# A change to a kernel

A Trainium2 kernel in raw Bass. Each change is traced through the code before it is run; then its result is given, and at the end why.

## The inputs

From the reference program:

~~~python
kernel_name = 'mk_perceiver_d2_seqx_r2_ca94e5'
~~~

The reference program's inputs, by name, type and shape:

~~~text
x: float32 [16, 64, 512]
ctx_1024: float32 [16, 512, 512]
mask_S2_ik0: int32 [512]
L0_xattn_qkv_w: float32 [1536, 512]
L0_xattn_proj_w: float32 [512, 512]
L0_xattn_proj_b: float32 [512]
L0_attn_Wq: float32 [512, 512]
L0_attn_bq: float32 [512]
L0_attn_Wk: float32 [512, 512]
L0_attn_bk: float32 [512]
L0_attn_Wv: float32 [512, 512]
L0_attn_bv: float32 [512]
L0_attn_Wp: float32 [32, 32]
L0_ffn_k0: bool [1024, 2048]
L0_ffn_k1: bool [2048, 2048]
L0_ffn_k2: bool [2048, 512]
L0_ffn_s0: float32 []
L0_ffn_s1: float32 []
L0_ffn_s2: float32 []
L1_xattn_Wq: float32 [512, 512]
L1_xattn_bq: float32 [512]
L1_xattn_Wk: float32 [512, 512]
L1_xattn_bk: float32 [512]
L1_xattn_Wv: float32 [512, 512]
L1_xattn_bv: float32 [512]
L1_attn_Wq: float32 [512, 1024]
L1_attn_bq: float32 [1024]
L1_attn_Wk: float32 [512, 1024]
L1_attn_bk: float32 [1024]
L1_attn_Wv: float32 [512, 1024]
L1_attn_bv: float32 [1024]
L1_attn_Wo: float32 [1024, 512]
L1_attn_bo: float32 [512]
L1_ffn_clip_x: float32 [1]
L1_ffn_clip_down: float32 [1]
L1_ffn_w_gate: float32 [1408, 512]
L1_ffn_w_up: float32 [1408, 512]
L1_ffn_w_down: float32 [512, 1408]
~~~

## The kernel

This version passes the check below. Parts that the changes do not touch are left out, as marked.

~~~python
from contextlib import ExitStack
import numpy as np
import concourse.bass as bass
from concourse import mybir
F32 = mybir.dt.float32
F32R = mybir.dt.float32r
F16 = mybir.dt.float16
BF16 = mybir.dt.bfloat16
U8 = mybir.dt.uint8
I32 = mybir.dt.int32
ALU = mybir.AluOpType
ACT = mybir.ActivationFunctionType
AX_X = mybir.AxisListType.X
P = 128
D = 512
KC = D // P
BATCH, SEQ = 16, 64
TOKENS = BATCH * SEQ
TILES = TOKENS // P
CTX = 512
MC = CTX // P
LN_EPS = 1e-5
SIGN_SHIFTS = (2.0 ** -4, 2.0 ** -5)
class Core:
    def __init__(self, nc):
        self.nc = nc
        self.sems = []
    def sbuf(self, stack, name, shape, dtype=F32):
        return stack.enter_context(self.nc.sbuf_tensor(name, shape, dtype))
    def psum(self, stack, name, shape, dtype=F32):
        return stack.enter_context(self.nc.psum_tensor(name, shape, dtype))
    def sem(self, stack, name):
        s = self.nc.alloc_semaphore(name)
        self.sems.append(s)
        return s
# ... lines 36 to 38 left out
        self.sems = []
class Front:
    def __init__(self, core, stack, tag):
        sb = lambda n, s, d=F32: core.sbuf(stack, f"{tag}_{n}", s, d)
# ... lines 43 to 45 left out
        self.xT_hi = sb("xT_hi", [P, KC, 2 * P], F32R)
        self.xT_lo = sb("xT_lo", [P, KC, 2 * P], F32R)
        self.stats_ok, self.var_ok, self.rstd_ok, self.xn_ok, self.xT_done, self.xhi_ok, self.xlo_ok = (
            core.sem(stack, f"{tag}_{n}") for n in ("stats_ok", "var_ok", "rstd_ok", "xn_ok", "xT_done", "xhi_ok", "xlo_ok"))
class HeadWeights:
    def __init__(self, core, stack, tag, m_hi, m_lo, wqT, wk_raw, wv_raw, wk_hi, wq_hi, wk_lo, wv_lo, io, scale):
        sb = lambda n, s, d=F32: core.sbuf(stack, f"{tag}_{n}", s, d)
        sem = lambda n: core.sem(stack, f"{tag}_{n}")
        self.core, self.io, self.scale = core, io, scale
        self.wk_raw, self.wv_raw, self.wqT = wk_raw, wv_raw, wqT
        self.wk_hi, self.wq_hi, self.wv_hi = wk_hi[:, :, :], wq_hi[:, :, :], m_hi[:, :, :]
        self.wk_lo, self.wq_lo, self.wv_lo = wk_lo[:, :, :], m_lo[:, :, :], wv_lo[:, :, :]
# ... lines 58 to 73 left out
    def load(self, sp):
        io, rows = self.io, lambda w: w.rearrange("(c p) n -> p c n", p=P)
# ... lines 76 to 103 left out
    def copy_queries(self, act, cs):
        for c in cs:
            act.wait_ge(self.prep_pe, 3 + c)
            act.copy(self.wq_hi[:, c, :], self.core.bank[self.G_BANK[c]][:, :]).then_inc(self.hi_ok, 1)
    def copy_raw(self, act, hi, raw):
        act.wait_ge(self.raw_in, 48)
        act.copy(hi, raw[:, :, :]).then_inc(self.hi_ok, 1)
# ... lines 111 to 120 left out
    def split_queries(self, dve, cs, made):
        for n, c in enumerate(cs):
            dve.wait_ge(self.hi_ok, made + n + 1)
            dve.tensor_tensor(self.wq_lo[:, c, :], self.core.bank[self.G_BANK[c]][:, :], self.wq_hi[:, c, :].bitcast(F32),
                              ALU.subtract).then_inc(self.lo_ok, 1)
    def split_raw(self, dve, lo, raw, hi, made):
# ... lines 127 to 133 stand in the diff
    PT = 2 * P
    with ExitStack() as st:
        sb = lambda n, s, d=F32: core.sbuf(st, f"{tag}_{n}", s, d)
        sem = lambda n: core.sem(st, f"{tag}_{n}")
        far = lambda n, s, d=F32, stack=st: stack.enter_context(nc.sbuf_tensor(f"{tag}_{n}", s, d, side="right"))
        if proj is None:
            with ExitStack() as early:
                vw_sb = far("vw", [P, KC, D], stack=early)
# ... lines 142 to 151 stand in the diff
            bq_sb = far("bq", [P, KC])
            bk_sb = far("bk", [P, KC])
# ... lines 154 to 163 left out
            clipped = [sb(f"clipped{s}", [P, CTX]) for s in range(2)]
            rowc = [sb(f"rowc{s}", [P, 2]) for s in range(2)]
        slot = lambda n, shape, d=F32: [sb(f"{n}{s}", shape, d) for s in range(2)]
        stats, mv, xn, xT_hi, xT_lo = front.stats, front.mv, front.xn, front.xT_hi, front.xT_lo
        qT = sb("qT", [P, KC, PT])
        e_sb = slot("e", [P, CTX])
# ... lines 170 to 177 stand in the diff
        cT, cN = context if context is not None else (slot("cT", [P, 2, KC, CTX]), slot("cN", [P, 2, MC, D]))
        bank = core.bank
        S_BANK = ET_BANK = AT_BANK = [0, 1]
        X_BANK = O_BANK = [2, 3]
        Q_BANK = [4, 5]
        AV_BANK = Y_BANK = [6, 7]
        M_BANK = [4, 5, 6, 7] if biases is None else [0, 1, 4, 5]
# ... lines 185 to 191 left out
        v_in = sem("value_weights_in")
# ... lines 193 to 201 left out
        vsplit = sem("vsplit")
# ... lines 203 to 216 left out
        aT_done = sem("aT_done")
        aT_ok = sem("aT_ok")
# ... lines 219 to 224 stand in the diff
        rows_v = ctx_rows.rearrange("(t b) (c p) d -> t p b c d", b=2, p=P)
        cols_v = ctx_cols.rearrange("(t b) (c p) m -> t p b c m", b=2, p=P)
        n_small = 2 if proj is not None else 3
        n_v = 2 if proj is not None else 1
        @block.sync
        def _(sp):
            if freed is not None:
                sp.wait_ge(*freed["weights"])
            for k in range(KC):
                for dst, src in ((qw_sb, qw), (kw_sb, kw)):
                    sp.dma_start(dst[:, k, :], src[k * P:(k + 1) * P, :]).then_inc(qk_in[k], 16)
                if k == 0 and x is not None:
                    tiles = x.rearrange("(t p) d -> p t d", p=P)
                    sp.dma_start(xres[:, 0:2, :], tiles[:, 0:2, :]).then_inc(first_x_in, 16)
                    sp.dma_start(ident[:, :], identity).then_inc(ident_in, 16)
            sp.dma_start(bias_sb[:, :], out_bias.partition_broadcast(P)).then_inc(small_in, 16)
            if context is not None:
                sp.dma_start(vw_sb[:, :, :], vw.rearrange("(c p) n -> p c n", p=P)).then_inc(v_in, 16)
            if proj is not None:
                sp.dma_start(mask_i[:, :], mask).then_inc(small_in, 16)
            else:
                sp.dma_start(bq_sb[:, :], biases[0]).then_inc(small_in, 16)
                sp.dma_start(bk_sb[:, :], biases[1]).then_inc(small_in, 16)
            if freed is not None:
                sp.wait_ge(*freed["context"])
# ... lines 250 to 254 left out
            if freed is not None:
                sp.wait_ge(*freed["rest"])
# ... lines 257 to 259 left out
            if context is None:
                sp.dma_start(vw_sb[:, :, :], vw.rearrange("(c p) n -> p c n", p=P)).then_inc(v_in, 16)
# ... lines 262 to 279 left out
        def _(pe):
# ... lines 281 to 321 left out
            def turn(i, last):
# ... lines 323 to 365 left out
                if proj is None:
                    for s in range(2):
                        pe.wait_ge(aT_ok, 2 * i + s + 1)
                        pe.wait_ge(vsplit, 2)
                        for n, (l, r) in enumerate(((aT_hi[s], v_hi), (aT_hi[s], v_lo), (aT_lo[s], v_hi))):
                            if n == 2:
                                pe.wait_ge(alo_ok, 2 * i + s + 1)
                            for k in range(KC):
                                mm = pe.matmul(bank[Y_BANK[s]][:, :], l[:, k, :], r[:, k, :],
                                               start=(n == 0 and k == 0), stop=(n == 2 and k == KC - 1))
                        mm.then_inc(y_done, 1)
                else:
                    if last and following is not None:
# ... lines 379 to 398 stand in the diff
            turn(TILES // 2 - 1, True)
        @block.scalar
        def _(act):
            act.preload_act_table(ACT.Exp)
            as_chunks = lambda ps: ps.rearrange("p (k n) -> p k n", k=KC)
            def copy_x(n, s):
                act.wait_ge(xT_done, 2 * n + s + 1)
                act.copy(xT_hi[:, :, s * P:(s + 1) * P], as_chunks(bank[X_BANK[s]][:, :])).then_inc(xhi_ok, 1)
            def copy_queries(n, half):
                act.wait_ge(q_done, 2 * n + half + 1)
                if proj is not None:
                    act.mul(qT[:, 2 * half:2 * half + 2, :], bank[Q_BANK[half]][:, :].rearrange("p (a n) -> p a n", a=2), scale).then_inc(qT_ok, 1)
                else:
                    for a in range(2):
                        c = 2 * half + a
                        ins = act.activation(qT[:, c, :], bank[Q_BANK[half]][:, a * PT:(a + 1) * PT], ACT.Identity,
                                             bias=u_col[:, c:c + 1], scale=scale)
                    ins.then_inc(qT_ok, 1)
            for c in range(KC):
                act.wait_ge(m_done, c + 1)
                act.copy(m_hi[:, c, :], bank[M_BANK[c]][:, :]).then_inc(m_hi_ok, 1)
            for s in range(2):
                copy_x(0, s)
            if proj is None:
                act.wait_ge(dve_prep, 1)
            for half in range(2):
                copy_queries(0, half)
# ... lines 426 to 432 stand in the diff
                    act.activation(e_sb[s][:, :], scores[:, :], ACT.Exp, bias=small[s][:, 0:1],
                                   accum_out=small[s][:, 1:2]).then_inc(e_ok, 1)
                    if s == 0 and (not last or following is not None):
                        for n in range(2):
                            copy_x(i + 1, n)
                    if proj is None:
                        act.wait_ge(eT_done, 2 * i + s + 1)
# ... lines 440 to 446 stand in the diff
                    act.wait_ge(av_done, 2 * i + s + 1)
                    act.wait_ge(rinv_ok, 2 * i + s + 1)
                    act.activation(a_sb[s][:, :], bank[AV_BANK[s]][:, :], ACT.Copy, scale=small[s][:, 2:3]).then_inc(a_ok, 1)
                    if s == 0 and last and following is not None:
# ... lines 451 to 469 stand in the diff
            def layernorm(first, n):
                for s in range(2):
                    dve.bn_stats(stats[:, s, :], xres[:, first + s, :]).then_inc(stats_ok, 1)
                dve.wait_ge(stats_ok, 2 * n + 2)
                dve.memset(core.spare[:, 0:1], 0.0)
                for s in range(2):
                    dve.bn_aggr(mv[:, s, 0:2], stats[:, s, :]).then_inc(var_ok, 1)
                dve.wait_ge(rstd_ok, 2 * n + 2)
                for s in range(2):
                    dve.tensor_scalar(xn[s][:, :], xres[:, first + s, :], mv[:, s, 0:1], mv[:, s, 3:4],
                                      ALU.subtract, ALU.mult).then_inc(xn_ok, 1)
            def split_x(n):
                for s in range(2):
                    dve.wait_ge(xhi_ok, 2 * n + s + 1)
                    at = slice(s * P, (s + 1) * P)
                    dve.tensor_tensor(xT_lo[:, :, at], as_chunks(bank[X_BANK[s]][:, :]), xT_hi[:, :, at].bitcast(F32),
                                      ALU.subtract).then_inc(xlo_ok, 1)
# ... lines 487 to 509 left out
            for c in range(KC):
                dve.wait_ge(m_hi_ok, c + 1)
                dve.tensor_tensor(m_lo[:, c, :], bank[M_BANK[c]][:, :], m_hi[:, c, :].bitcast(F32), ALU.subtract).then_inc(m_lo_ok, 1)
            split_x(0)
            if proj is None:
                dve.wait_ge(rows_done, 1)
                dve.tensor_scalar(w_row[:, :], bank[6][:, :], scale, None, ALU.mult)
                dve.tensor_scalar(u_col[:, :], bank[7][:, 0:KC], scale, None, ALU.mult)
                dve.tensor_scalar(row0[:, :], bank[7][:, KC:KC + 1], scale, None, ALU.mult).then_inc(dve_prep, 1)
                dve.wait_ge(dve_prep, 1)
# ... lines 520 to 530 stand in the diff
                        dve.tensor_scalar(clipped[s][:, :], bank[S_BANK[s]][:, :], rowc[s][:, 1:2], -clip,
                                          ALU.add, ALU.max).then_inc(clip_ok, 1)
                        dve.wait_ge(clip_ok, 4 * i + 2 * s + 1)
                        dve.tensor_scalar(clipped[s][:, :], clipped[s][:, :], clip, None, ALU.min).then_inc(clip_ok, 1)
# ... lines 535 to 539 left out
                    if s == 0 and (not last or following is not None):
                        split_x(i + 1)
                    if s == 0 and last and following is not None:
                        following.scale_square(dve)
                if first and proj is None:
                    dve.wait_ge(vsplit, 1)
                    dve.tensor_tensor(v_lo[:, :, :], vw_sb[:, :, :], v_hi[:, :, :].bitcast(F32), ALU.subtract).then_inc(vsplit, 1)
                for s in range(2):
                    dve.wait_ge(e_ok, 2 * i + s + 1)
                    dve.reciprocal(small[s][:, 2:3], small[s][:, 1:2]).then_inc(rinv_ok, 1)
                    if proj is not None:
                        dve.wait_ge(eT_done, 2 * i + s + 1)
# ... lines 552 to 578 stand in the diff
            def rstd(n):
                pool.wait_ge(var_ok, 2 * n + 2)
                pool.tensor_tensor(mv[:, :, 2], mv[:, :, 1], core.eps[:, 0:1].to_broadcast([P, 2]), ALU.add).then_inc(rstd_ok, 1)
                pool.wait_ge(rstd_ok, 2 * n + 1)
                pool.tensor_tensor(mv[:, :, 3], mv[:, :, 2], core.minus_half[:, 0:1].to_broadcast([P, 2]), ALU.pow).then_inc(rstd_ok, 1)
            if biases is not None:
                pool.wait_ge(small_in, 16 * n_small)
                pool.memset(ones[:, :], 1.0).then_inc(prep, 1)
                for n, (mix, weights, by) in enumerate(((q_mix, qw_sb, bk_sb), (k_mix, kw_sb, bq_sb))):
                    for k in range(KC):
# ... lines 589 to 592 left out
                        pool.tensor_scalar(part[:, :], weights[:, k, :], by[:, k:k + 1], None, ALU.mult).then_inc(mix_ok, 1)
# ... lines 594 to 602 left out
            if x is not None:
                pool.memset(core.minus_half[:, :], -0.5).then_inc(const_ok, 1)
                pool.memset(core.eps[:, :], LN_EPS).then_inc(const_ok, 1)
# ... lines 606 to 620 stand in the diff
    xres, ident = core.xres, core.ident
    HD = D // heads
    PT = 2 * P
# ... lines 624 to 626 left out
    with ExitStack() as st:
        sb = lambda n, s, d=F32: core.sbuf(st, f"{tag}_{n}", s, d)
        sem = lambda n: core.sem(st, f"{tag}_{n}")
        bq_col, bk_col, bk_spread, out_bias, spread = weights.bq_col, weights.bk_col, weights.bk_spread, weights.out_bias, weights.spread
        wk_hi, wq_hi, wv_hi = weights.wk_hi, weights.wq_hi, weights.wv_hi
        wk_lo, wq_lo, wv_lo = weights.wk_lo, weights.wq_lo, weights.wv_lo
        stats, mv, xn, xT_hi, xT_lo = front.stats, front.mv, front.xn, front.xT_hi, front.xT_lo
# ... lines 634 to 645 left out
        scales_in, sgn, out_scale = sign_scales
        s_abs = sb("s_abs", [P, 4])
        bank = core.bank
        K_BANK = [4, 5]
        Q_BANK = [0, 1]
        S_BANK = [[0, 1], [2, 3]]
        F_BANK = [4, 5]
        V_BANK = [6, 7]
# ... lines 654 to 688 left out
        as_chunks = lambda ps: ps.rearrange("p (k n) -> p k n", k=KC)
# ... lines 690 to 696 left out
        def _(pe):
# ... lines 698 to 749 left out
            def turn(i, first, last):
                if first:
                    pe.wait_ge(weights.lo_ok, 2 + KC)
                pe.wait_ge(xhi_ok, 2 * (FIRST + i) + 2)
                pe.wait_ge(xlo_ok, 2 * (FIRST + i) + 2)
                project_transposed(K_BANK, wk_hi, wk_lo, k_done)
                project_transposed(Q_BANK, wq_hi, wq_lo, q_done)
                pe.wait_ge(k0_ok, i + 1)
                pe.wait_ge(q_read, 2 * i + 1)
                scores(0, 0)
                pe.wait_ge(k1_ok, i + 1)
                pe.wait_ge(q_read, 2 * i + 2)
                scores(0, 1)
                if not first:
                    transpose_signs(i - 1)
                if not first:
                    pe.wait_ge(att_ok, 2 * i)
                project_values(0)
                scores(1, 0)
                scores(1, 1)
                project_values(1)
                if not last:
                    pe.wait_ge(e_ok, 4 * i + 2)
                    transpose_x(i + 1)
                if not first:
                    pe.wait_ge(flo_ok, 2 * i)
                transpose_weights(i, 0, 0)
                transpose_weights(i, 0, 1)
                transpose_weights(i, 1, 0)
                attend(i, 0)
                transpose_weights(i, 1, 1)
                attend(i, 1)
# ... lines 782 to 801 left out
            def turn(i, first, last):
                act.wait_ge(k_done, 2 * i + 1)
                for c in range(2):
                    for j in range(4):
                        ins = act.activation(k_diag[:, c, :, j, :],
                                             bank[K_BANK[0]][:, c * PT:(c + 1) * PT].rearrange("p (t n) -> p t n", n=SEQ),
                                             ACT.Identity, bias=bk_spread[:, c, j:j + 1], scale=spread[:, j:j + 1])
                ins.then_inc(k0_ok, 1)
                for g in range(2):
                    act.wait_ge(q_done, 2 * i + g + 1)
                    for a in range(2):
                        c = 2 * g + a
                        ins = act.activation(qT[:, c, :], bank[Q_BANK[g]][:, a * PT:(a + 1) * PT], ACT.Identity,
                                             bias=bq_col[:, c:c + 1])
                    ins.then_inc(q_read, 1)
                exponentials(i, 0, 0)
                exponentials(i, 0, 1)
                if not first:
                    for s in range(2):
                        act.wait_ge(fT_done, 2 * i + s - 1)
                        act.copy(fT_hi[:, :, bass.ts(2 * i + s - 2, P)], as_chunks(bank[F_BANK[s]][:, :])).then_inc(fhi_ok, 1)
                act.wait_ge(v_done, 2 * i + 1)
                if first:
                    act.wait_ge(set_ok, 1)
                for b in range(2):
                    for a in range(2):
                        v_pairs = bank[V_BANK[0]][SEQ * b:SEQ * (b + 1), :].rearrange("p (m a e) -> p m a e", a=2, e=HD)
                        ins = act.copy(v_diag[0][SEQ * a:SEQ * (a + 1), b, :, a, :], v_pairs[:, :, a, :])
                ins.then_inc(v0_ok, 1)
                exponentials(i, 1, 0)
                if not last:
                    copy_x(i + 1)
                exponentials(i, 1, 1)
# ... lines 835 to 953 left out
            def rstd(n):
                pool.wait_ge(var_ok, 2 * (FIRST + n) + 2)
                pool.tensor_tensor(mv[:, :, 2], mv[:, :, 1], core.eps[:, 0:1].to_broadcast([P, 2]), ALU.add).then_inc(rstd_ok, 1)
                pool.wait_ge(rstd_ok, 2 * (FIRST + n) + 1)
                pool.tensor_tensor(mv[:, :, 3], mv[:, :, 2], core.minus_half[:, 0:1].to_broadcast([P, 2]), ALU.pow).then_inc(rstd_ok, 1)
# ... lines 959 to 972 left out
            def turn(i, first, last, again=True):
                if not first:
                    normalise_signs(i - 1, again)
                for s in range(2):
                    pool.wait_ge(xn_ok, 2 * (FIRST + i) + s + 1)
                    pool.tensor_tensor(xres[:, 2 * i + s, :], xres[:, 2 * i + s, :], out_bias[:, :], ALU.add).then_inc(xb_ok, 1)
                if not last:
                    rstd(i + 1)
# ... lines 981 to 985 left out
def rotary_attention(core, tag, heads, wq, wk, wv, bq, bk, bv, scale, mask, rope, wo, bo, ahead):
# ... lines 987 to 989 left out
    F = heads * HD
    NB = F // D
    FC = F // P
    GROUPS = 4
    AB = FC // GROUPS
    PT = 2 * P
    PAIRS = heads // 2
    HB = D // HD
    TURNS = TILES // 2
    with ExitStack() as st:
        sb = lambda n, s, d=F32: core.sbuf(st, f"{tag}_{n}", s, d)
        sem = lambda n: core.sem(st, f"{tag}_{n}")
# ... lines 1002 to 1009 left out
        wq_lo, wk_lo, wv_lo = (w_lo[n] for n in "qkv")
        wo_lo = sb("wo_lo", [P, FC, D], F32R)
        aT_hi = sb("aT_hi", [P, FC, P], F32R)
        aT_lo = sb("aT_lo", [P, FC, P], F32R)
        wq_hi, wk_hi, wv_hi = (sb(f"w{n}_hi", [P, KC, F], F32R) for n in "qkv")
# ... lines 1015 to 1021 left out
        xT_hi = sb("xT_hi", [P, KC, PT], F32R)
        xT_lo = sb("xT_lo", [P, KC, PT], F32R)
# ... lines 1024 to 1038 left out
        bank = core.bank
        S_BANK = [[0, 1], [2, 3]]
        PROJ_BANK = [4, 5, 0, 1]
        PT_BANK = [4, 5]
        V_BANK = [[6, 7], [0, 1]]
        AV_BANK = [6, 7]
        AT_BANK = [[0, 1], [4, 5]]
# ... lines 1046 to 1077 left out
        aT_ok = sem("aT_ok")
        alo_ok = sem("alo_ok")
# ... lines 1080 to 1083 left out
        block = st.enter_context(nc.Block())
# ... lines 1085 to 1098 left out
        as_chunks = lambda ps: ps.rearrange("p (k n) -> p k n", k=4)
# ... lines 1100 to 1224 left out
        def _(act):
# ... lines 1226 to 1239 left out
            def turn(i, first):
                for m, (done, read, col, by) in enumerate(((k_done, k_read, bk_col, 1.0), (q_done, q_read, bq_col, scale))):
                    for g in range(GROUPS):
                        act.wait_ge(done, GROUPS * i + g + 1)
                        if 4 * m + g > 0:
                            act.wait_ge(prod_ok, 8 * i + 4 * m + g)
                        for a in range(2):
                            c = g + GROUPS * a
                            ins = act.activation(pair[:, a, :], bank[PROJ_BANK[g]][:, a * PT:(a + 1) * PT], ACT.Identity,
                                                 bias=col[:, c:c + 1], scale=by)
                        ins.then_inc(read, 1)
                        if first and g % 2 == 1:
                            split_piece((2 + m) * NB + g // 2)
                def copy_weights(s):
                    for n in range(2):
                        act.wait_ge(pT_done, 4 * i + 2 * s + n + 1)
                        act.copy(pT[n][:, :, :], as_chunks(bank[PT_BANK[n]][:, :])).then_inc(pT_ok, 1)
                def copy_outputs(s):
                    act.wait_ge(aT_done, 2 * i + s + 1)
                    for n in range(NB):
                        act.copy(aT_hi[:, 4 * n:4 * n + 4, :], as_chunks(bank[AT_BANK[s][n]][:, :])).then_inc(aT_ok, 1)
                for s in range(2):
                    for n in range(2):
                        act.wait_ge(max_ok, 4 * i + 2 * s + n + 1)
                        for j in range(8):
                            h = 8 * n + j
                            ins = act.activation(e_sb[n][:, j * SEQ:(j + 1) * SEQ], bank[S_BANK[s][n]][:, j * SEQ:(j + 1) * SEQ], ACT.Exp,
                                                 bias=nmax[s][:, h:h + 1], accum_out=total[s][:, h:h + 1])
                        ins.then_inc(e_ok, 1)
                    copy_weights(s)
                copy_x(i + 1)
                copy_outputs(0)
                copy_outputs(1)
# ... lines 1273 to 1276 left out
        def _(dve):
            def layernorm(first, n):
                for s in range(2):
                    dve.bn_stats(stats[:, s, :], xres[:, first + s, :]).then_inc(stats_ok, 1)
                dve.wait_ge(stats_ok, 2 * n + 2)
                dve.memset(core.spare[:, 0:1], 0.0)
                for s in range(2):
                    dve.bn_aggr(mv[:, s, 0:2], stats[:, s, :]).then_inc(var_ok, 1)
                dve.wait_ge(rstd_ok, 2 * n + 2)
                for s in range(2):
                    dve.tensor_scalar(xn[s][:, :], xres[:, first + s, :], mv[:, s, 0:1], mv[:, s, 3:4],
                                      ALU.subtract, ALU.mult).then_inc(xn_ok, 1)
# ... lines 1289 to 1308 left out
            def copy_values(i, s, banks=range(NB)):
                for n in banks:
                    dve.wait_ge(v_done, NB * (2 * i + s) + n + 1)
                    for b in range(2):
                        for a in range(2):
                            half = slice(SEQ * b, SEQ * (b + 1))
                            pairs = lambda ap: ap.rearrange("p (m a e) -> p m a e", a=2, e=HD)[:, :, a, :]
                            dst = v_diag[SEQ * a:SEQ * (a + 1), b, n * HB // 2:(n + 1) * HB // 2, a, :]
                            ins = dve.tensor_tensor(dst, pairs(bank[V_BANK[s][n]][half, :]), pairs(bv_row[half, n * D:(n + 1) * D]), ALU.add)
# ... lines 1318 to 1333 left out
            def split_outputs(i, s):
                for n in range(NB):
                    dve.wait_ge(aT_ok, NB * (2 * i + s) + n + 1)
                    ins = dve.tensor_tensor(aT_lo[:, 4 * n:4 * n + 4, :], as_chunks(bank[AT_BANK[s][n]][:, :]),
# ... lines 1338 to 1343 left out
            def turn(i, first):
# ... lines 1345 to 1347 left out
                def spread_keys(s, g):
                    if 4 * s + g >= 2:
                        dve.wait_ge(s_done, 8 * i + 4 * s + g - 1)
                    for a in range(AB):
                        ins = dve.tensor_tensor(
# ... lines 1353 to 1356 left out
                for n in range(2 * GROUPS):
# ... lines 1358 to 1365 left out
                    for t in range(2):
                        ins = dve.tensor_tensor(flat(prods[t]), flat(pair[:, :, :]), table(t), ALU.mult)
# ... lines 1368 to 1402 left out
        def _(pool):
            def rstd(n):
                pool.wait_ge(var_ok, 2 * n + 2)
                pool.tensor_tensor(mv[:, :, 2], mv[:, :, 1], core.eps[:, 0:1].to_broadcast([P, 2]), ALU.add).then_inc(rstd_ok, 1)
                pool.wait_ge(rstd_ok, 2 * n + 1)
                pool.tensor_tensor(mv[:, :, 3], mv[:, :, 2], core.minus_half[:, 0:1].to_broadcast([P, 2]), ALU.pow).then_inc(rstd_ok, 1)
            rstd(0)
            pool.memset(v_diag[:, :, :, :, :], 0.0).then_inc(set_ok, 1)
            pool.wait_ge(small_in, 16 * n_small)
            with pool.Fori(0, TURNS) as i:
# ... lines 1413 to 1415 left out
                for n in range(2 * GROUPS):
                    dst = (kT if n < GROUPS else qT)[:, n % GROUPS, :, :]
                    pool.wait_ge(prod_ok, 8 * i + n + 1)
# ... lines 1419 to 1425 stand in the diff
    HC = H // P
    HALVES = 2
    HT = TOKENS // HALVES
    RAW = KC
    with ExitStack() as st:
        sb = lambda n, s, d=F32: core.sbuf(st, f"{tag}_{n}", s, d)
        sem = lambda n: core.sem(st, f"{tag}_{n}")
        w1_sb = sb("w1", [P, HC, HC, P], BF16)
        w2_sb = sb("w2", [P, HC, D], BF16)
        raw = [bits[:, n, :] for n in range(RAW)]
        a_hi = sb("a_hi", [P, HC, HT], F16)
        a_lo = sb("a_lo", [P, HC, HT], F16)
        with ExitStack() as early:
# ... lines 1439 to 1444 left out
        rstd = sb("rstd", [P, 2])
# ... lines 1446 to 1533 left out
        def _(dve):
# ... lines 1535 to 1540 left out
            def split_last():
                for s in range(2):
                    dve.wait_ge(xhi_ok, s + 1)
                    at = slice((TILES - 2 + s) * P, (TILES - 1 + s) * P)
                    dve.tensor_tensor(xT_lo[:, :, at], x_bank[s][:, :].rearrange("p (k n) -> p k n", k=KC), xT_hi[:, :, at],
                                      ALU.subtract).then_inc(xlo_ok, 1)
            for half in range(HALVES):
                for layer in range(2):
# ... lines 1549 to 1552 left out
                    with dve.Fori(0, HC // 2) as i:
                        for s in range(2):
# ... lines 1555 to 1557 left out
                            dve.tensor_tensor(lo[:, 2 * i + s, :], act32[s][:, :], hi[:, 2 * i + s, :], ALU.subtract).then_inc(hlo_ok, 1)
# ... lines 1559 to 1565 left out
        def _(pool):
# ... lines 1567 to 1572 left out
            pool.tensor_tensor(rstd[:, :], var[:, :], core.minus_half[:, 0:1].to_broadcast([P, 2]), ALU.pow).then_inc(rstd_ok, 1)
            for f in range(HC):
                if f < 4:
                    pool.wait_ge(h_done, 4 * f + 3)
                else:
                    pool.wait_ge(h_done, HC + f - 3)
# ... lines 1579 to 1584 stand in the diff
                pool.tensor_scalar(w2_sb[:, k * n:k * n + k, :], raw[n].rearrange("p (k f) -> p k f", k=k), 2.0, -1.0,
                                   ALU.mult, ALU.add).then_inc(w2_ok, 1)
        return {"weights": (h_done, 3 * HC), "context": (h_done, 4 * HC), "rest": (y_read, TILES + 2)}
def quantized_ffn(core, tag, w_gate, w_up, w_down, clips, out):
    nc = core.nc
    xres, ident = core.xres, core.ident
    I = w_gate.shape[0]
# ... lines 1592 to 1597 left out
    with ExitStack() as st:
        sb = lambda n, s, d=F32: core.sbuf(st, f"{tag}_{n}", s, d)
        sem = lambda n: core.sem(st, f"{tag}_{n}")
        with ExitStack() as early:
            xn = core.sbuf(early, f"{tag}_xn", [P, TILES, D])
# ... lines 1603 to 1619 left out
        rstd = sb("rstd", [P, TILES])
# ... lines 1621 to 1674 left out
        block = st.enter_context(nc.Block())
# ... lines 1676 to 1796 left out
        def _(dve):
# ... lines 1798 to 1887 left out
            for t in range(TILES):
                at = slice(t * P, (t + 1) * P)
                dve.wait_ge(hr_a, t + 1)
                dve.tensor_scalar(inner_q[:, :, at], inner[:, :, at], ROUND - QMAX - 1.0, ROUND, ALU.max, ALU.subtract).then_inc(hr_b, 1)
# ... lines 1892 to 1898 left out
        def _(pool):
            pool.wait_ge(var_ok, TILES + 1)
            pool.tensor_tensor(rstd[:, :], var[:, :], expo[:, :], ALU.pow).then_inc(rstd_ok, 1)
# ... lines 1902 to 1911 left out
def program(nc, io):
    with ExitStack() as stack:
        core = Core(nc)
        core.xres = core.sbuf(stack, "xres", [P, TILES, D])
        core.ident = core.sbuf(stack, "ident", [P, P])
        core.minus_half = core.sbuf(stack, "minus_half", [P, 1])
        core.eps = core.sbuf(stack, "eps", [P, 1])
        core.stats = core.sbuf(stack, "stats", [P, TILES, 6])
        core.spare = core.sbuf(stack, "spare", [P, 8])
        core.bank = [core.psum(stack, f"bank{n}", [P, D]) for n in range(8)]
        core.identity_b = io["identity_b"]
        core.spread = io["spread"]
        rows = lambda w: w.rearrange("(c p) n -> p c n", p=P)
        sign_stack = ExitStack()
        phases = ExitStack()
        with ExitStack() as queries_weights:
# ... lines 1928 to 1942 stand in the diff
            sign_inputs = tuple(sign_stack.enter_context(nc.sbuf_tensor(f"f0_{n}", [P, KC, TOKENS], F16, side="right"))
                                for n in ("xT_hi", "xT_lo"))
            sgn, out_scale, scales_in = (sign_stack.enter_context(nc.sbuf_tensor(f"f0_{n}", [P, width], F32, side="right"))
                                         for n, width in (("sgn", 2), ("out_scale", 1), ("scales_in", 3)))
# ... lines 1947 to 1953 stand in the diff
        with ExitStack() as st:
            left = lambda n, s, d=F32: core.sbuf(st, f"x1_{n}", s, d)
            context = [[left(f"{n}{s}", [P, 2, KC, CTX]) for s in range(2)] for n in ("cT", "cN")]
            right = lambda stack, n, s, d=F32: stack.enter_context(nc.sbuf_tensor(f"x1_{n}", s, d, side="right"))
            with ExitStack() as early:
                qw, kw = (right(early, n, [P, KC, D]) for n in ("qw", "kw"))
            outputs = [[right(st, f"{n}{s}", [P, KC, P], F32R) for s in range(2)] for n in ("aT_hi", "aT_lo")]
# ... lines 1961 to 1963 left out
            cross_attention(core, block, "x1", front, qw, kw, m_hi, m_lo, io["ctx_rows"], io["ctx_cols"], io["x1_qw"], io["x1_kw"],
                            io["x1_vw"], io["x1_vb"], float(1.0 / np.sqrt(D).astype(np.float32)), biases=(io["x1_qb"], io["x1_kb"]),
                            clip=100.0, ahead=[(rows(io[f"s1_w{n}"]), on_chip[n][:, :, :]) for n in "kq"], context=context, outputs=outputs, freed=freed)
# ... lines 1967 to 1972 left out
def layout(inp):
# ... lines 1974 to 1983 left out
    io = {
# ... lines 1985 to 2021 left out
OUT = "out_0_dram"
def kernel(**inputs):
# ... lines 2024 to 2027 left out
    io = {n: nc.dram_tensor(f"in_{n}_dram", a.shape, mybir.dt.from_np(a.dtype), kind="ExternalInput").ap() for n, a in arrays.items()}
    io["out"] = nc.dram_tensor(OUT, (TOKENS, D), F32, kind="ExternalOutput").ap()
# ... lines 2030 to 2032 left out
~~~

## The check

Each version is built for the chip and then run in the instruction-level simulator with its race detector on. The run must end, and the outputs must be finite and agree with the reference within bounds. A version can fail by a data race, a semaphore race, a deadlock, NaN or inf, wrong values, a read of memory that it has not written, or a refusal by the build. The simulator fills memory that was never written with NaN and refuses most reads of bytes that still belong to an earlier tile.

## Change 1, to the kernel above

~~~diff
--- before.py
+++ after.py
@@ -127,7 +127,7 @@
         dve.wait_ge(self.hi_ok, made)
         dve.tensor_tensor(lo, raw[:, :, :], hi.bitcast(F32), ALU.subtract).then_inc(self.lo_ok, 1)
 def cross_attention(core, block, tag, front, qw_sb, kw_sb, m_hi, m_lo, ctx_rows, ctx_cols, qw, kw, vw, out_bias, scale, mask=None, proj=None,
-                    biases=None, clip=None, ahead=(), x=None, identity=None, following=None, context=None, outputs=None, freed=None):
+                    biases=None, clip=None, ahead=(), x=None, identity=None, following=None, spare_weights=None, context=None, outputs=None, freed=None):
     nc = core.nc
     xres, ident = core.xres, core.ident
     HALF = D // 2
@@ -142,10 +142,12 @@
             v_lo = far("v_lo", [P, KC, D], F32R)
             v_hi = sb("v_hi", [P, KC, D], F32R)
         else:
-            vw_sb = sb("vw", [P, KC, D])
+            with ExitStack() as early:
+                vw_sb, proj_sb = (core.sbuf(early, f"{tag}_{n}", [P, KC, D]) for n in ("vw", "proj"))
+            v_lo, p_lo = (sb(n, [P, KC, D], F32R) for n in ("v_lo", "p_lo"))
+            v_hi, p_hi = spare_weights
         bias_sb = (sb if proj is not None else far)("bias", [P, D])
         if proj is not None:
-            proj_sb = sb("proj", [P, KC, D])
             mask_i = sb("mask_i", [P, MC], I32)
             mask_sb = sb("mask", [P, MC])
         else:
@@ -170,8 +172,11 @@
         eT = slot("eT", [P, MC, P])
         a_sb = slot("a", [P, D])
         if proj is not None:
-            aT = slot("aT", [P, KC, P])
-            o_sb = slot("o", [P, 2, HALF])
+            aT_hi = slot("aT_hi", [P, KC, P], F32R)
+            aT_lo = slot("aT_lo", [P, KC, P], F32R)
+            o_sb = slot("o", [P, KC, 2, SEQ])
+            o_hi = slot("o_hi", [P, KC, 2 * SEQ], F32R)
+            o_lo = slot("o_lo", [P, KC, 2 * SEQ], F32R)
         else:
             aT_hi, aT_lo = outputs
         small = slot("small", [P, 4])
@@ -219,6 +224,9 @@
         alo_ok = sem("alo_ok")
         o_done = sem("o_done")
         o_ok = sem("o_ok")
+        v_lo_ok = sem("value_lo_ok")
+        ohi_ok = sem("o_hi_ok")
+        olo_ok = sem("o_lo_ok")
         y_done = sem("y_done")
         xb_ok = sem("xb_ok")
         x_ok = sem("x_ok")
@@ -379,20 +387,23 @@
                         pe.wait_ge(xlo_ok, 2 * i + 4)
                     for s in range(2):
                         pe.wait_ge(aT_ok, 2 * i + s + 1)
-                        pe.wait_ge(v_in, 16 * n_v)
-                        for b in range(2):
+                        pe.wait_ge(v_lo_ok, 1)
+                        for n, (l, r) in enumerate(((aT_hi[s], v_hi), (aT_hi[s], v_lo), (aT_lo[s], v_hi))):
+                            if n == 2:
+                                pe.wait_ge(alo_ok, 2 * i + s + 1)
                             for k in range(KC):
-                                for h in range(2):
-                                    mm = pe.matmul(bank[O_BANK[s]][SEQ * h:SEQ * (h + 1), b * HALF:(b + 1) * HALF],
-                                                   aT[s][:, k, SEQ * b:SEQ * (b + 1)], vw_sb[:, k, h * HALF:(h + 1) * HALF],
-                                                   start=(k == 0), stop=(k == KC - 1))
+                                mm = pe.matmul(bank[O_BANK[s]][:, :], l[:, k, :], r[:, k, :],
+                                               start=(n == 0 and k == 0), stop=(n == 2 and k == KC - 1))
                         mm.then_inc(o_done, 1)
                     for s in range(2):
-                        pe.wait_ge(o_ok, 2 * i + s + 1)
-                        for k in range(KC):
-                            for b in range(2):
-                                mm = pe.matmul(bank[Y_BANK[s]][SEQ * b:SEQ * (b + 1), :], o_sb[s][:, b, SEQ * k:SEQ * (k + 1)],
-                                               proj_sb[:, k, :], start=(k == 0), stop=(k == KC - 1))
+                        pe.wait_ge(ohi_ok, 2 * i + s + 1)
+                        pe.wait_ge(v_lo_ok, 2)
+                        for n, (l, r) in enumerate(((o_hi[s], p_hi), (o_hi[s], p_lo), (o_lo[s], p_hi))):
+                            if n == 2:
+                                pe.wait_ge(olo_ok, 2 * i + s + 1)
+                            for k in range(KC):
+                                mm = pe.matmul(bank[Y_BANK[s]][:, :], l[:, k, :], r[:, k, :],
+                                               start=(n == 0 and k == 0), stop=(n == 2 and k == KC - 1))
                         mm.then_inc(y_done, 1)
             with pe.Fori(0, TILES // 2 - 1) as i:
                 turn(i, False)
@@ -426,7 +437,7 @@
             if proj is None:
                 act.wait_ge(v_in, 16 * n_v)
                 act.copy(v_hi[:, :, :], vw_sb[:, :, :]).then_inc(vsplit, 1)
-            def turn(i, last):
+            def turn(i, last, first=False):
                 for s in range(2):
                     act.wait_ge(max_ok, 2 * i + s + 1)
                     scores = bank[S_BANK[s]] if proj is not None else clipped[s]
@@ -440,7 +451,10 @@
                         act.copy(eT[s][:, :, :], as_chunks(bank[ET_BANK[s]][:, :])).then_inc(eT_ok, 1)
                 if not last:
                     copy_queries(i + 1, 0)
-                elif following is not None:
+                if first and proj is not None:
+                    act.wait_ge(v_in, 16 * n_v)
+                    act.copy(v_hi[:, :, :], vw_sb[:, :, :]).then_inc(vsplit, 1)
+                if last and following is not None:
                     following.copy_queries(act, (0, 1))
                     following.copy_raw(act, following.wk_hi, following.wk_raw)
                 for s in range(2):
@@ -451,19 +465,23 @@
                         following.copy_queries(act, (2, 3))
                 for s in range(2):
                     act.wait_ge(aT_done, 2 * i + s + 1)
-                    dst = aT[s] if proj is not None else aT_hi[s]
-                    act.copy(dst[:, :, :], as_chunks(bank[AT_BANK[s]][:, :])).then_inc(aT_ok, 1)
+                    act.copy(aT_hi[s][:, :, :], as_chunks(bank[AT_BANK[s]][:, :])).then_inc(aT_ok, 1)
                     if s == 0 and not last:
                         copy_queries(i + 1, 1)
+                if first and proj is not None:
+                    act.copy(p_hi[:, :, :], proj_sb[:, :, :]).then_inc(vsplit, 1)
                 if proj is not None:
                     for s in range(2):
                         act.wait_ge(o_done, 2 * i + s + 1)
-                        act.copy(o_sb[s][:, :, :], bank[O_BANK[s]][:, :].rearrange("p (b n) -> p b n", b=2)).then_inc(o_ok, 1)
+                        for h in range(2):
+                            for b in range(2):
+                                ins = act.copy(o_sb[s][SEQ * h:SEQ * (h + 1), :, b, :],
+                                               bank[O_BANK[s]][SEQ * b:SEQ * (b + 1), h * HALF:(h + 1) * HALF].rearrange("p (k n) -> p k n", k=KC))
+                        ins.then_inc(o_ok, 1)
                         if s == 0 and last and following is not None:
                             following.copy_raw(act, following.wv_hi, following.wv_raw)
-            with act.Fori(0, TILES // 2 - 1) as i:
-                turn(i, False)
-            turn(TILES // 2 - 1, True)
+            for i in range(TILES // 2):
+                turn(i, i == TILES // 2 - 1, first=i == 0)
         @block.vector
         def _(dve):
             as_chunks = lambda ps: ps.rearrange("p (k n) -> p k n", k=KC)
@@ -520,11 +538,8 @@
                 row_constants(0)
             if x is not None:
                 dve.wait_ge(rest_x_in, 16)
+            layernorm(2, 1)
             def turn(i, last, first=False):
-                if not last:
-                    layernorm(2 * i + 2, i + 1)
-                elif following is not None:
-                    layernorm(0, i + 1)
                 for s in range(2):
                     if proj is None:
                         dve.wait_ge(s_done, 2 * i + s + 1)
@@ -552,27 +567,43 @@
                         dve.tensor_tensor(eT[s][:, :, :], as_chunks(bank[ET_BANK[s]][:, :]),
                                           mask_sb[:, :].rearrange("p (k o) -> p k o", o=1).to_broadcast([P, MC, P]),
                                           ALU.mult).then_inc(eT_ok, 1)
+                if first and proj is not None:
+                    dve.wait_ge(vsplit, 1)
+                    dve.tensor_tensor(v_lo[:, :, :], vw_sb[:, :, :], v_hi[:, :, :].bitcast(F32), ALU.subtract).then_inc(v_lo_ok, 1)
                 if last and following is not None:
                     following.keep_bias(dve)
                     following.split_queries(dve, (0, 1), 0)
                     following.split_raw(dve, following.wk_lo, following.wk_raw, following.wk_hi, 3)
                     following.split_queries(dve, (2, 3), 3)
-                    following.split_raw(dve, following.wv_lo, following.wv_raw, following.wv_hi, 6)
                 if proj is None:
                     if not last:
                         row_constants(i + 1)
+                for s in range(2):
+                    dve.wait_ge(aT_ok, 2 * i + s + 1)
+                    dve.tensor_tensor(aT_lo[s][:, :, :], as_chunks(bank[AT_BANK[s]][:, :]),
+                                      aT_hi[s][:, :, :].bitcast(F32), ALU.subtract).then_inc(alo_ok, 1)
+                if first and proj is not None:
+                    dve.wait_ge(vsplit, 2)
+                    dve.tensor_tensor(p_lo[:, :, :], proj_sb[:, :, :], p_hi[:, :, :].bitcast(F32), ALU.subtract).then_inc(v_lo_ok, 1)
+                if proj is not None:
                     for s in range(2):
-                        dve.wait_ge(aT_ok, 2 * i + s + 1)
-                        dve.tensor_tensor(aT_lo[s][:, :, :], as_chunks(bank[AT_BANK[s]][:, :]),
-                                          aT_hi[s][:, :, :].bitcast(F32), ALU.subtract).then_inc(alo_ok, 1)
+                        dve.wait_ge(o_ok, 2 * i + s + 1)
+                        rows = o_sb[s][:, :, :, :].rearrange("p k b n -> p k (b n)")
+                        dve.tensor_copy(o_hi[s][:, :, :], rows).then_inc(ohi_ok, 1)
+                        dve.wait_ge(ohi_ok, 2 * i + s + 1)
+                        dve.tensor_tensor(o_lo[s][:, :, :], rows, o_hi[s][:, :, :].bitcast(F32), ALU.subtract).then_inc(olo_ok, 1)
+                if last and following is not None:
+                    following.split_raw(dve, following.wv_lo, following.wv_raw, following.wv_hi, 6)
+                if i + 2 < TILES // 2:
+                    layernorm(2 * i + 4, i + 2)
+                elif following is not None and not last:
+                    layernorm(0, i + 2)
                 for s in range(2):
                     dve.wait_ge(y_done, 2 * i + s + 1)
                     dve.wait_ge(xb_ok, 2 * i + s + 1)
                     dve.tensor_tensor(xres[:, 2 * i + s, :], bank[Y_BANK[s]][:, :], xres[:, 2 * i + s, :], ALU.add).then_inc(x_ok, 1)
-            turn(0, False, first=True)
-            with dve.Fori(1, TILES // 2 - 1) as i:
-                turn(i, False)
-            turn(TILES // 2 - 1, True)
+            for i in range(TILES // 2):
+                turn(i, i == TILES // 2 - 1, first=i == 0)
             dve.wait_ge(x_ok, TILES + 2)
         @block.gpsimd
         def _(pool):
@@ -606,15 +637,15 @@
                 pool.wait_ge(const_ok, 2)
             rstd(0)
             pool.wait_ge(small_in, 16 * n_small)
+            rstd(1)
             def turn(i, last):
-                if not last or following is not None:
-                    rstd(i + 1)
                 for s in range(2):
                     pool.wait_ge(xn_ok, 2 * i + s + 1)
                     pool.tensor_tensor(xres[:, 2 * i + s, :], xres[:, 2 * i + s, :], bias_sb[:, :], ALU.add).then_inc(xb_ok, 1)
-            with pool.Fori(0, TILES // 2 - 1) as i:
-                turn(i, False)
-            turn(TILES // 2 - 1, True)
+                if i + 2 < TILES // 2 or (following is not None and not last):
+                    rstd(i + 2)
+            for i in range(TILES // 2):
+                turn(i, i == TILES // 2 - 1)
         return x_ok
 def head_attention(core, block, tag, heads, front, weights, x_done, sign_weights, sign_inputs, sign_scales):
     nc = core.nc
@@ -1419,7 +1450,7 @@
                     pool.tensor_tensor(dst[:, 0, :], prods[0][:, 0, :], prods[1][:, 1, :], ALU.subtract)
                     pool.tensor_tensor(dst[:, 1, :], prods[1][:, 0, :], prods[0][:, 1, :], ALU.add).then_inc(rope_ok, 1)
                 rstd(i + 1)
-def sign_mlp(core, block, tag, w0_sb, bits, xT_hi, xT_lo, w1, w2, sgn, out_scale, bits_read):
+def sign_mlp(core, block, tag, w0_sb, bits, xT_hi, xT_lo, w1, w2, sgn, out_scale, bits_read, finished):
     nc = core.nc
     xres, ident = core.xres, core.ident
     H = w1.shape[0] * P
@@ -1579,6 +1610,7 @@
                 pool.wait_ge(raw_in[f % RAW], 16 * (f // RAW + 1))
                 pool.tensor_scalar(w1_sb[:, f, :, :], raw[f % RAW].rearrange("p (k f) -> p k f", k=HC), 2.0, -1.0,
                                    ALU.mult, ALU.add).then_inc(w1_ok, 1)
+            nc.clear_and_free_semaphores(finished)
             for n in range(W2_RAW):
                 pool.wait_ge(raw_in[n], 16 * (HC // RAW + 1))
                 k = H // D
@@ -1928,15 +1960,22 @@
             shared = lambda n, s, d=F32: core.sbuf(queries_weights, n, s, d)
             wqT = shared("s0_wqT", [P, KC, D])
             with ExitStack() as early:
-                qw, kw, wk_raw, wv_raw = (core.sbuf(early, n, [P, KC, D]) for n in ("x0_qw", "x0_kw", "s0_wk_raw", "s0_wv_raw"))
+                cT0 = core.sbuf(early, "x0_cT0", [P, 2, KC, CTX])
+                wk_raw, wv_raw, qw, kw = (core.sbuf(early, n, [P, KC, D]) for n in ("s0_wk_raw", "s0_wv_raw", "x0_qw", "x0_kw"))
             wk_hi, wq_hi, wk_lo, wv_lo = (shared(f"s0_{n}", [P, KC, D], F32R) for n in ("wk_hi", "wq_hi", "wk_lo", "wv_lo"))
+            spare_weights = [shared(f"x0_{n}", [P, KC, D], F32R) for n in ("v_hi", "p_hi")]
             m_hi, m_lo = (shared(f"x0_{n}", [P, KC, D], F32R) for n in ("m_hi", "m_lo"))
             front = Front(core, queries_weights, "x0")
             weights = HeadWeights(core, queries_weights, "s0", m_hi, m_lo, wqT, wk_raw, wv_raw, wk_hi, wq_hi, wk_lo, wv_lo, io, 32 ** -0.5)
+            context_stack = ExitStack()
+            context = [[cT0, core.sbuf(context_stack, "x0_cT1", [P, 2, KC, CTX])],
+                       [core.sbuf(context_stack, f"x0_cN{s}", [P, 2, MC, D]) for s in range(2)]]
             block = phases.enter_context(nc.Block())
             x_done = cross_attention(core, block, "x0", front, qw, kw, m_hi, m_lo, io["ctx_rows"], io["ctx_cols"],
                                      io["x0_qw"], io["x0_kw"], io["x0_vw"], io["x0_pb"], (D // 8) ** -0.5, mask=io["mask"],
-                                     proj=io["x0_pw"], x=io["x"], identity=io["identity"], following=weights)
+                                     proj=io["x0_pw"], x=io["x"], identity=io["identity"], following=weights, spare_weights=spare_weights,
+                                     context=context)
+            context_stack.close()
             hidden = io["f0_w0"].shape[3]
             w0, upper = (sign_stack.enter_context(nc.sbuf_tensor(f"f0_{n}", [P, KC, hidden], dtype, side="right"))
                          for n, dtype in (("w0", BF16), ("upper_bits", U8)))
@@ -1947,7 +1986,8 @@
             lower = queries_weights.enter_context(nc.sbuf_tensor("f0_lower_bits", [P, KC, hidden], U8, side="right"))
             bits_read = head_attention(core, block, "s0", 16, front, weights, x_done, (io["f0_w0"], upper, lower, w0, io["f0_scales"]),
                                        sign_inputs, (scales_in, sgn, out_scale))
-        freed = sign_mlp(core, block, "f0", w0, upper, *sign_inputs, io["f0_w1"], io["f0_w2"], sgn, out_scale, bits_read)
+        finished, core.sems = core.sems, []
+        freed = sign_mlp(core, block, "f0", w0, upper, *sign_inputs, io["f0_w1"], io["f0_w2"], sgn, out_scale, bits_read, finished)
         sign_stack.close()
         held = ExitStack()
         on_chip = {n: core.sbuf(held, f"s1_w{n}_ahead", [P, KC, 2 * D]) for n in "kq"}
~~~

### Trace

**Step 1. Hunks in order.**
- Signature: `spare_weights` is added.
- x0 weights: `vw`, `proj` sit in a closed `early` stack; `v_lo`, `p_lo` reuse the space; `v_hi, p_hi = spare_weights`.
- Buffers: `aT_hi/aT_lo`, `o` as `[P, KC, 2, SEQ]`, `o_hi/o_lo`.
- Semaphores: `v_lo_ok`, `ohi_ok`, `olo_ok`.
- PE: O and Y become three F32R passes each, into banks 2,3 and 6,7.
- ACT: unrolled; splits `v_hi`, `p_hi`; writes `o_sb` by four copies.
- DVE: `layernorm` runs two turns ahead; adds `v_lo`, `p_lo`, `aT_lo`, `o_hi`, `o_lo`; `wv_lo` moves later.
- Pool: `rstd` two ahead, unrolled.
- sign_mlp: `nc.clear_and_free_semaphores(finished)` between the w1 and w2 loops.
- program: `cT0` in `early`, spare weights, passed context.

**Step 2. Does the new O/Y arithmetic match the old?** Old O placed batch b, half h at partitions `SEQ*h`, columns `b*HALF`. New O has rows 64b+token and 512 columns. The copy sends `bank[O_BANK[s]][SEQ*b..., h*HALF...]`, split as (k, n) with n=64, to `o_sb[SEQ*h..., k, b, n]`. The old `lhsT` was `o_sb[s][:, b, SEQ*k:SEQ*(k+1)]` writing output rows 64b+j; the new `o_hi[s][:, k, :]` has column 64b+n, so the rows agree. `proj_sb[:, k, :]` is still the partner. Each group is 12 matmuls with `start` on the first and `stop` on the last, 512 fp32 columns, one bank. The values agree.

**Step 3. Who writes v_hi and p_hi, and over what?** At 8192 B each, the early stack is cT0 0-16K, wk_raw 16-24K, wv_raw 24-32K, qw 32-40K, kw 40-48K. Afterwards come wk_hi 0-8K, wq_hi 8-16K, wk_lo 16-24K, wv_lo 24-32K, v_hi 32-40K, p_hi 40-48K, m_hi, m_lo. So v_hi covers qw, p_hi covers kw. ACT writes them in turn 0, after `act.wait_ge(m_done, c + 1)` for c=3, when the product of qw and kw is finished. wk_lo lies exactly on wk_raw and wv_lo on wv_raw, an aligned in-place subtraction.

**Step 4. Can wk_hi or wq_hi overwrite cT0 while it is read?** The last context tile in slot 0 is tile 6 (turn 3, s=0). `following.copy_queries(act, (0, 1))` follows both exponentials, hence `max_ok` 7 and 8, which need the scores of tiles 6 and 7. cT serves the scores and cN the value product, by its row layout. The uses of cT inside the omitted PE lines cannot be seen, but by these waits the scores have completed.

**Step 5. The in-place split of vw and proj.** ACT waits `v_in` 32 (n_v=2), then copies and sets vsplit 1; DVE waits 1 and writes v_lo over vw at identical addresses. For proj it waits 2. PE waits `v_lo_ok` 1 before O and 2 before Y; both come from DVE in order. `context` being non-None moves the vw DMA up beside the bias load; the proj DMA is in omitted lines. Its destination is still named `proj_sb`.

**Step 6. Deadlock in turn 0?** ACT sets vsplit 1 after `copy_queries(1, 0)`; DVE finished `split_x(1)` and the eT copies before waiting. DVE then makes aT_lo, which needs only aT_hi. ACT makes p_hi after both aT_hi copies. DVE's vsplit-2 wait comes after alo_ok, so PE reaches O, ACT reaches o_ok, and DVE makes o_hi. Last turn: ACT copies wv after o_ok 7; DVE splits wv after both o copies. Left at its old place, before aT_lo, that wait would have closed a cycle; it was moved. No cycle shows.

**Step 7. Bank reuse.** DVE now reads AT_BANK 0,1, which are also S_BANK. PE waits `alo_ok` 2i+s+1 inside O, before turn i+1's scores. Banks 2,3: ACT's O read precedes `o_ok`, DVE passes it on by `ohi_ok`, and PE waits that before Y and thus before any later transposes into them. Removal of PE's `o_ok` wait is covered.

**Step 8. Buffers across turns.** ACT rewrites o_sb after `o_done` of turn i+1; PE had waited `olo_ok` of turn i first. o_hi and o_lo are rewritten after that same o_done, which follows Y(i), since the Trainium skill's TensorE page has matmuls complete in program order. aT_hi is rewritten after aT_done(i+1), past alo_ok(i). DVE's own read of o_hi is preceded by `dve.wait_ge(ohi_ok, ...)`, as the VectorE page's stale-read warning requires.

**Step 9. Layernorm two ahead.** n=1 runs before turn 0, then n=2, 3 at the ends of turns 0, 1, and n=4 on tiles 0,1 at the end of turn 2 when `following` exists. Pool runs rstd 0, 1, 2, 3, 4 under matching conditions. The xn overwrite at the end of turn i follows `split_x(i+1)`, whose xhi_ok wait implies the transposes are over. For x1, `row_constants(i+1)` stands before layernorm i+2. Turn 2's n=4 reads tiles written in turn 0, with many DVE instructions and waits between. xb_ok of a turn precedes rstd of i+2, so DVE's rstd wait does not block it.

**Step 10. The clear.** Pool has waited h_done 2*HC-4, in the second layer, so PE, ACT and DVE are inside f0. `raw_in` for the last f shows SP beyond the w1 raw loads and any wait on `bits_read` ahead of them. Reuse in x1: SP starts with `freed["weights"]` = h_done 3*HC. Pool's `w2_ok` follows the clear; half 0's output would need it before half 1's layers, though the PE wait is omitted. The placement is ordered on that reading. A late f0 wait on an old semaphore in omitted lines remains the uncertainty.

**Step 11. Space.** Core about 17.2 KB, wqT 8192, shared 65536, front 12368, context 49152, x0 locals 16384+2048+32+4*4096+8192+12288+32 = 55360: about 207,800 B. The SBUF page gives about 208 KiB usable. Some 5 KB are left for HeadWeights' omitted small tensors; a [P, D] bias plus columns fits.

**Step 12. Right-side tensors of s0.** x0 now reaches nearer the top, where `w0` and `upper` are put. s0's SP waits are omitted; `x_done` is passed in for ordering. Nothing printed shows an unguarded load.

**Step 13. Forecast.** No printed line breaks. The riskiest access is wk_hi/wq_hi over cT0, closed by `act.wait_ge(max_ok, 2 * i + s + 1)`; next come the clear and the s0 loads over x0's enlarged region. A pass is expected.

Verdict before the run: it passes the check (chance of passing: 69 in 100).

### Result

The version passed the check. It also gave the right result on a Trainium2 chip.

## Why change 1 passed

A near version failed with a semaphore race:

~~~text
SemaphoreRace: SP (I-3718) increments semaphore 107:x1_qk_weights_in0 from 0 to 16 but is not ordered after Pool (I-3714), which cleared it: on hardware the increment may land before that and be discarded.
~~~

From that version to this one:

~~~diff
--- before.py
+++ after.py
@@ -1611,4 +1611,5 @@
                 pool.tensor_scalar(w1_sb[:, f, :, :], raw[f % RAW].rearrange("p (k f) -> p k f", k=HC), 2.0, -1.0,
                                    ALU.mult, ALU.add).then_inc(w1_ok, 1)
+            nc.clear_and_free_semaphores(finished)
             for n in range(W2_RAW):
                 pool.wait_ge(raw_in[n], 16 * (HC // RAW + 1))
@@ -1616,5 +1617,4 @@
                 pool.tensor_scalar(w2_sb[:, k * n:k * n + k, :], raw[n].rearrange("p (k f) -> p k f", k=k), 2.0, -1.0,
                                    ALU.mult, ALU.add).then_inc(w2_ok, 1)
-            nc.clear_and_free_semaphores(finished)
         return {"weights": (h_done, 3 * HC), "context": (h_done, 4 * HC), "rest": (y_read, TILES + 2)}
 def quantized_ffn(core, tag, w_gate, w_up, w_down, clips, out):
~~~

The clear is where this change could most easily break. `nc.clear_and_free_semaphores(finished)` frees the x0 and s0 semaphores, and x1 then takes a freed number: the near version's message names semaphore 107 as `x1_qk_weights_in0`. SP's first x1 act is `sp.wait_ge(*freed["weights"])`, that is `h_done` at 3*HC; only then does it issue the weight loads that increment `qk_in[k]`. So the clear must be ordered before `h_done` reaches 3*HC.

In the near version the clear was Pool's last call in `sign_mlp`, after the `w2_ok` increments. Nothing that raises `h_done` to 3*HC waits on an instruction issued after it, so SP's increment is "not ordered after Pool (I-3714), which cleared it".

In the passing version the clear stands before the w2 loop. Pool's later `.then_inc(w2_ok, 1)` follows it, and the consumer of w2 in the first half waits for that; the second half's first layer, which carries `h_done` from 2*HC to 3*HC, comes later still. The consumer's wait lies in lines left out, so that link is likely rather than printed. The rule, that an increment must be ordered after the clear, comes from the message.

The trace in hindsight. The forecast was right. Step 10 decided it: it linked the clear, `w2_ok` after it, and SP's `freed["weights"]` at 3*HC, and admitted that the PE wait is omitted. The result settles that doubt and the one about a late f0 wait.

Step 13 ranks wk_hi/wq_hi over cT0 as "the riskiest access" and puts the clear next; the near version's failure is at the clear.

Step 3's "wk_lo lies exactly on wk_raw" recounts correctly: both at 16-24K. Step 11's parts sum to about 207,800 B, as written, though its front figure rests partly on omitted lines. Steps 4, 5, 10 and 12 also rest on left-out lines; the pass settles them for the simulator, and the chip run gave the right result.

To carry over. When a semaphore clear-and-free is added or moved, check that the old phase's increments and waits come before it; then find each other engine's first increment in the next phase that reuses the numbers, and check that some instruction issued after the clear on the clearing engine is waited for, through a chain, before each of those increments.
